# A change to a kernel

A Trainium2 kernel in raw Bass. Each change is traced through the code before it is run; then its result is given, and at the end why.

## The inputs

From the reference program:

~~~python
kernel_name = 'mk_recurrent_d1_jaxref_r8_f9bd36'
~~~

The reference program's inputs, by name, type and shape:

~~~text
L0_attn_x: float32 [1, 2048, 128]
L0_attn_w_qkv: float32 [3072, 128]
L0_attn_w_fproj: float32 [64, 32]
L0_attn_b_fproj: float32 [64]
L0_attn_w_out: float32 [128, 1024]
L0_attn_b_out: float32 [128]
L0_ffn_router_w: float32 [128, 64]
L0_ffn_router_b: float32 [64]
L0_ffn_w1: float32 [64, 128, 32]
L0_ffn_b1: float32 [64, 32]
L0_ffn_w2: float32 [64, 32, 128]
L0_ffn_b2: float32 [64, 128]
L0_ffn_sw1: float32 [2, 128, 256]
L0_ffn_sb1: float32 [2, 256]
L0_ffn_sw2: float32 [2, 256, 128]
L0_ffn_sb2: float32 [2, 128]
~~~

## The kernel

This version passes the check below. Parts that the changes do not touch are left out, as marked.

~~~python
from contextlib import ExitStack
import numpy as np
import concourse.bass as bass
from concourse import mybir
F32 = mybir.dt.float32
F32R = mybir.dt.float32r
F16 = mybir.dt.float16
U32 = mybir.dt.uint32
ALU = mybir.AluOpType
ACT = mybir.ActivationFunctionType
AX = mybir.AxisListType
RMAX = bass.bass_isa.ReduceOp.absmax
P = 128
N = 2048
D = 128
NT = N // P
H = 16
DH = 64
PAIRS = H // 2
QC = 512
NQ = N // QC
QT = QC // P
STEPS = N // (2 * P)
UNITS = 2 * NQ
PAIR_STEPS = UNITS * STEPS
PF = 4
KC = N // 512
LEAD = 3
WCOLS = 5 * DH
E = 64
TOPK = 8
HID = 2560
NB = HID // P
NBR = 2048 // P
EPS = 1e-5
SCALE = DH ** -0.5
VW = 2 * DH + 2
OW = 2 * DH + 1
DMA = 16
MOVES = 18
MAX_AT = 2
PROJ_AT = (0, 3, 7, 9)
ROT_AT = (1, 5, 8, 11)
V_AT = (15, 23)
SPLIT_AT = 24
def dve_low(L):
    return 512 if 2 <= L % (NQ * STEPS) < 17 else 384
# ... lines 48 to 69 left out
PRE = head_items() + max_items(0) + [("turn_max", 0)] + max_items(1)[:2 * (STEPS - MAX_AT)]
A1 = len(PRE) + sum(len(items(0, s, False)) for s in range(STEPS))
AP = sum(len(items(U, s, False)) for U in range(1, UNITS + 1) for s in range(STEPS))
def program(nc, x, w_head, wqkv_all, wf, bf, four, cos, sin, w_out, b_out, rw, rb, w1, b1, w2, b2, sb2,
            expand, eye, out):
    ctx = ExitStack()
    with ctx:
        def sb(name, shape, dt, where=ctx):
            return where.enter_context(nc.sbuf_tensor(name, shape, dt))
        def sem(name):
            return ctx.enter_context(nc.semaphore(name))
        gate = sb("gate", [P, NT, D], F32)
        xh16 = sb("xh16", [P, N], F16)
        xl16 = sb("xl16", [P, N], F16)
        cos_sb = sb("cos_sb", [P, N], F32)
        sin_sb = sb("sin_sb", [P, N], F32)
        fenc = sb("fenc", [P, N], F32)
        eye_sb = sb("eye_sb", [P, P], F32)
        bout_sb = sb("bout_sb", [P, D], F32)
        wmax = sb("wmax", [P, 4], F32)
        early = ExitStack()
        x_sb = sb("x_sb", [P, NT, D], F32, early)
        xn = sb("xn", [P, NT, D], F32, early)
        x_hi = sb("x_hi", [P, N], F32R, early)
        x_lo = sb("x_lo", [P, N], F32R, early)
        stats = sb("stats", [P, NT, 6], F32, early)
        mv = sb("mv", [P, NT, 2], F32, early)
        rs = sb("rs", [P, 4, NT], F32, early)
        wqkv_sb = sb("wqkv_sb", [P, 3 * H * DH], F32, early)
        four_sb = sb("four_sb", [32, N], F32, early)
        wf_sb = sb("wf_sb", [32, P], F32, early)
        bf_sb = sb("bf_sb", [P, 1], F32, early)
        rw_sb = sb("rw_sb", [P, E], F32, early)
        rw_hi = sb("rw_hi", [P, E], F32R, early)
        rw_lo = sb("rw_lo", [P, E], F32R, early)
        rb_sb = sb("rb_sb", [P, E], F32, early)
        logit = sb("logit", [P, NT, E], F32, early)
# ... lines 107 to 110 left out
        cwt = sb("cwt", [P, NT, 2, E], F32, early)
        cw = sb("cw", [P, N], F32R, early)
        ex_in = sb("ex_in", [P, NBR, P], F32, early)
        ex = sb("ex", [P, NBR, P], F32R, early)
        w1_sb = sb("w1_sb", [P, HID], F32, early)
        w1_hi = sb("w1_hi", [P, HID], F32R, early)
        w1_lo = sb("w1_lo", [P, HID], F32R, early)
        b1_sb = sb("b1_sb", [P, NB], F32, early)
        w2_sb = sb("w2_sb", [P, NB, D], F32, early)
        b2_sb = sb("b2_sb", [P, D], F32, early)
        b2_hi = sb("b2_hi", [P, D], F32R, early)
        b2_lo = sb("b2_lo", [P, D], F32R, early)
        sb2_sb = sb("sb2_sb", [P, 2], F32, early)
        sb2_sum = sb("sb2_sum", [P, 1], F32, early)
        act_h = sb("act_h", [P, 2, 512], F32, early)
        hid = sb("hid", [P, 2, 512], F32, early)
        gate_t = sb("gate_t", [P, 512], F32, early)
        early.close()
# ... lines 129 to 153 left out
        ps_s = ctx.enter_context(nc.psum_tensor("ps_s", [P, 2, 2, 512], F32))
        ps_a = ctx.enter_context(nc.psum_tensor("ps_a", [P, 2, 512], F32))
        ps_o = ctx.enter_context(nc.psum_tensor("ps_o", [P, 2, 512], F32))
        ld_again = sem("ld_again")
        ld_x, ld_mlp, ld_pos = sem("ld_x"), sem("ld_mlp"), sem("ld_pos")
        dve_seq = sem("dve_seq")
        var_ready, std_ready = sem("var_ready"), sem("std_ready")
        xn_ready, xt_ready, x_split = sem("xn_ready"), sem("xt_ready"), sem("x_split")
        fenc_ready = sem("fenc_ready")
        wmax_ready, wvall_ready = sem("wmax_ready"), sem("wvall_ready")
        logit_ready, shifted, exps = sem("logit_ready"), sem("shifted"), sem("exps")
        cw_tok, cw_turned, cw_ready = sem("cw_tok"), sem("cw_turned"), sem("cw_ready")
        h_ready, c_ready, sil_ready = sem("h_ready"), sem("c_ready"), sem("sil_ready")
        hid_ready, y_done = sem("hid_ready"), sem("y_done")
        gate_sil, gate_turned, gate_done = sem("gate_sil"), sem("gate_turned"), sem("gate_done")
        w_loaded, w_high, w_split = sem("w_loaded"), sem("w_high"), sem("w_split")
# ... lines 170 to 179 left out
        MLP_LOADS = 13
# ... lines 181 to 184 left out
        def _(sp):
            sp.dma_start(x_sb[:], x[0].rearrange("(t p) d -> p t d", p=P)).then_inc(ld_x, DMA)
            sp.dma_start(eye_sb[:], eye).then_inc(ld_x, DMA)
            for dst, src in ((rw_sb, rw), (rb_sb, rb), (wf_sb, wf), (bf_sb, bf), (four_sb, four),
                             (wqkv_sb, wqkv_all), (w1_sb, w1), (b1_sb, b1), (ex_in, expand), (w2_sb, w2),
                             (b2_sb, b2), (sb2_sb, sb2), (bout_sb, b_out)):
                sp.dma_start(dst[:], src).then_inc(ld_mlp, DMA)
            sp.dma_start(cos_sb[:], cos).then_inc(ld_pos, DMA)
            sp.dma_start(sin_sb[:], sin).then_inc(ld_pos, DMA)
            sp.wait_ge(gate_done, 4)
            sp.dma_start(w_in[:], w_head[0]).then_inc(w_loaded, DMA)
            def move(first, end, a, chunks):
                sp.wait_ge(lo_done, chunks + end)
                c = slice(first * 512, end * 512)
                for dst, src, p0 in ((qm1[a][0:DH, c], qk_hi, 0), (qm1[a][DH:P, c], qk_lo, 0),
                                     (km1[a][0:DH, c], qk_hi, DH), (km1[a][DH:P, c], qk_hi, DH),
                                     (qm2[a][0:DH, c], qk_hi, 0), (km2[a][0:DH, c], qk_lo, DH)):
                    sp.dma_start(dst.bitcast(F32), src[p0:p0 + DH, c].bitcast(F32)).then_inc(moved, DMA)
            def max_row(U, consumed):
                a, qc = (U // NQ) % 2, U % NQ
                sp.wait_ge(aux_free, consumed)
                for part in range(2):
                    sp.dma_start(qm2[a][DH + part:DH + part + 1, qc * QC:(qc + 1) * QC].bitcast(F32)
# ... lines 208 to 244 left out
            sp.wait_ge(pl_dve, PAIRS * PAIR_STEPS)
            sp.wait_ge(pl_pool, PAIRS * PAIR_STEPS)
            sp.dma_start(x_again, x[0].rearrange("(t p) d -> p t d", p=P)).then_inc(ld_again, DMA)
            for c in range(NQ):
                sp.wait_ge(fin, c + 1)
                sp.dma_start(out_v[:, QT * c:QT * c + QT, :], o_sb[:, QT * c:QT * c + QT, :]).then_inc(stored, DMA)
            sp.wait_ge(stored, NQ * DMA)
        @block.tensor
        def _(pe):
            mm = nc.tensor.matmul
            def mm3(dst, s_hi, s_lo, m_hi, m_lo, start=True, stop=True):
                mm(dst, s_hi, m_hi, start=start, stop=False)
                mm(dst, s_lo, m_hi, start=False, stop=False)
                return mm(dst, s_hi, m_lo, start=False, stop=stop)
            pe.wait_ge(ld_x, 2 * DMA)
            for c in range(4):
                pe.wait_ge(xn_ready, c + 1)
                for i in range(4):
                    last = nc.tensor.transpose(ps_s[:, c // 2, c % 2, i * P:(i + 1) * P], xn[:, 4 * c + i, :], eye_sb[:])
                last.then_inc(xt_ready, 1)
            pe.wait_ge(x_split, 4)
            pe.wait_ge(ld_mlp, MLP_LOADS * DMA)
            for c in range(4):
                mm(ps_s[:, c // 2, c % 2, :], wf_sb[:], four_sb[:, c * 512:(c + 1) * 512], start=True, stop=True)\
                    .then_inc(fenc_ready, 1)
            pe.wait_ge(dve_seq, 1)
            for i in range(NT):
                dst = ps_o[:, i // 8, (i % 8) * E:(i % 8 + 1) * E]
# ... lines 273 to 276 left out
            pe.wait_ge(cw_tok, 1)
            for c in range(4):
                if c >= 2:
                    pe.wait_ge(cw_ready, c - 1)
                for i in range(4):
                    last = nc.tensor.transpose(ps_a[:, c % 2, i * P:(i + 1) * P], cwt[:, 4 * c + i, :, :], eye_sb[:])
                last.then_inc(cw_turned, 1)
            pe.wait_ge(cw_ready, 4)
            with pe.Fori(0, 4) as tc:
                tok = bass.ts(tc, 512)
                def down(j):
                    if j < NBR:
                        pe.wait_ge(hid_ready, tc * NBR + (j + 1))
                    else:
                        pe.wait_ge(sil_ready, tc * NB + (j + 1))
                    mm(ps_o[:, 0, :], w2_sb[:, j, :], hid[:, j % 2, :], start=False, stop=(j == NB - 1))\
                        .then_inc(y_done, 1)
                mm(ps_o[:, 0, :], b2_hi[:], cw[:, tok], start=True, stop=False)
                mm(ps_o[:, 0, :], b2_lo[:], cw[:, tok], start=False, stop=False)
                for j in range(NB):
                    if j >= 2:
                        pe.wait_ge(sil_ready, tc * NB + (j - 1))
                    c = slice(j * P, (j + 1) * P)
                    mm3(ps_s[:, j % 2, 0, :], w1_hi[:, c], w1_lo[:, c], x_hi[:, tok], x_lo[:, tok]).then_inc(h_ready, 1)
                    if j < NBR:
                        mm(ps_s[:, j % 2, 1, :], ex[:, j, :], cw[:, tok], start=True, stop=True).then_inc(c_ready, 1)
                    if j >= 1:
                        down(j - 1)
                down(NB - 1)
                pe.wait_ge(gate_sil, tc + 1)
                for i in range(4):
                    last = nc.tensor.transpose(ps_a[:, 0, i * P:(i + 1) * P], gate_t[:, i * P:(i + 1) * P], eye_sb[:])
                last.then_inc(gate_turned, 1)
            pe.wait_ge(gate_done, 4)
            def aux(it, k, g, hn, wo_count, turned):
                kind, bank = it[0], k % 2
                dst = ps_a[:, bank, :]
                if k >= 2:
                    pe.wait_ge(aux_free, k - 1 + AP * g)
                if kind == "max":
                    _, U, qt, kc = it
                    a, qc = (U // NQ) % 2, U % NQ
                    if qc == 0 and qt == 0 and kc == 0:
                        pe.wait_ge(moved, DMA * MOVES * (U // NQ + 1) + 2 * DMA * MOVES * g)
                    q0 = qc * QC + qt * P
                    last = mm(dst, qm1[a][:, q0:q0 + P], km1[a][:, kc * 512:(kc + 1) * 512], start=True, stop=True)
                elif kind == "turn_max":
                    U = it[1]
                    pe.wait_ge(max_ready, U + 1 + UNITS * g)
                    last = mm(ps_a[0:QT, bank, 0:P], max_n[:, U % 2, :], eye_sb[:], start=True, stop=True)
                elif kind in ("proj", "rot"):
                    if it == ("proj", 0):
                        pe.wait_ge(w_split, hn + 1)
                    w = slice(0, P) if kind == "proj" else slice(P, 2 * P)
                    t = slice(it[1] * 512, (it[1] + 1) * 512)
                    last = mm3(dst, w_hi[:, w], w_lo[:, w], xh16[:, t], xl16[:, t])
                elif kind == "v":
                    for i in range(8):
                        t = slice((8 * it[1] + i) * P, (8 * it[1] + i + 1) * P)
                        last = mm3(dst[:, i * DH:(i + 1) * DH], xh16[:, t], xl16[:, t], w_hi[:, 2 * P:], w_lo[:, 2 * P:])
                elif kind == "turn_o":
                    pe.wait_ge(o_ready, NQ + it[1] + 1 + UNITS * g)
                    for i in range(QT):
                        last = nc.tensor.transpose(dst[:, i * P:(i + 1) * P], o_sb[:, QT * it[1] + i, :], eye_sb[:])
                else:
                    pe.wait_ge(aux_free, turned + AP * g)
                    pe.wait_ge(wo_loaded, wo_count)
                    for i in range(QT):
                        last = mm(dst[:, i * P:(i + 1) * P], ot_sb[:, i * P:(i + 1) * P], wo_sb[:], start=True, stop=True)
                last.then_inc(aux_ready, 1)
            def scores(L, i, g):
                U = L // STEPS
# ... lines 349 to 361 left out
            def times_v(L, n, g):
                U = L // STEPS
# ... lines 364 to 385 left out
            def unit(U, g, k, last):
                turned = 0
                for s in range(STEPS):
                    L = U * STEPS + s
# ... lines 390 to 421 left out
        def _(act):
            act.wait_ge(var_ready, 1)
            nc.scalar.activation(rs[:, 1, :], rs[:, 0, :], ACT.Sqrt).then_inc(std_ready, 1)
            act.wait_ge(shifted, 1)
            nc.scalar.activation(prob[:], logit[:], ACT.Exp).then_inc(exps, 1)
            act.wait_ge(cw_ready, 4)
            with act.Fori(0, 4) as tc:
                for j in range(NB):
                    act.wait_ge(h_ready, tc * NB + (j + 1))
                    if j < NBR:
                        if j >= 2:
                            act.wait_ge(hid_ready, tc * NBR + (j - 1))
                        dst = act_h[:, j % 2, :]
                    else:
                        act.wait_ge(y_done, tc * NB + (j - 1))
                        dst = hid[:, j % 2, :]
                    nc.scalar.activation(dst, ps_s[:, j % 2, 0, :], ACT.Silu, bias=b1_sb[:, j:j + 1]).then_inc(sil_ready, 1)
                act.wait_ge(y_done, tc * NB + NB)
                nc.scalar.activation(gate_t[:], ps_o[:, 0, :], ACT.Silu, bias=sb2_sum[:, 0:1]).then_inc(gate_sil, 1)
            act.wait_ge(gate_done, 4)
            def exp_step(L, g):
                act.wait_ge(s_ready, L + 1 + PAIR_STEPS * g)
                if L >= PF:
                    act.wait_ge(pl_dve, L - PF + 1 + PAIR_STEPS * g)
                    act.wait_ge(pl_pool, L - PF + 1 + PAIR_STEPS * g)
                if L >= 4:
                    act.wait_ge(pv_done, L - 3 + PAIR_STEPS * g)
                nc.scalar.activation(pf[:, L % PF, :].rearrange("p (i q) -> p i q", i=2), ps_s[:, L % 2, :, :],
                                     ACT.Exp, scale=SCALE)
                nc.scalar.activation(ph[:, L % 4, :].rearrange("p (i q) -> p i q", i=2), ps_s[:, L % 2, :, :],
                                     ACT.Exp, scale=SCALE).then_inc(probs_ready, 1)
            def high_part(c, hn, first):
                if c == 0 and not first:
                    act.wait_ge(moved, DMA * MOVES * hn)
# ... lines 456 to 462 left out
            def unit(U, g, last):
                for s in range(STEPS):
                    L = U * STEPS + s
# ... lines 466 to 484 left out
        def _(dve):
            V = nc.vector
            seq = [0]
            def link(ins):
                seq[0] += 1
                ins.then_inc(dve_seq, 1)
                dve.wait_ge(dve_seq, seq[0])
            dve.wait_ge(ld_mlp, MLP_LOADS * DMA)
            V.tensor_copy(rw_hi[:], rw_sb[:]).then_inc(w_high, 1)
            dve.wait_ge(w_high, 1)
            link(V.tensor_tensor(rw_lo[:], rw_sb[:], rw_hi[:].bitcast(F32), ALU.subtract))
            dve.wait_ge(ld_x, 2 * DMA)
            for i in range(NT):
                st = V.bn_stats(stats[:, i, :], x_sb[:, i, :])
# ... lines 499 to 501 left out
            link(st)
            V.tensor_scalar(rs[:, 0, :], mv[:, :, 1], EPS, None, ALU.add).then_inc(var_ready, 1)
            dve.wait_ge(std_ready, 1)
            link(V.reciprocal(rs[:, 2, :], rs[:, 1, :]))
# ... lines 506 to 509 left out
            for i in range(NT):
                ins = V.tensor_scalar(xn[:, i, :], x_sb[:, i, :], mv[:, i, 0:1], rs[:, 1, i:i + 1], ALU.subtract, ALU.mult)
                if i % 4 == 3:
                    ins.then_inc(xn_ready, 1)
            for c in range(4):
                dve.wait_ge(xt_ready, c + 1)
                t = slice(c * 512, (c + 1) * 512)
                link(V.tensor_copy(x_hi[:, t], ps_s[:, c // 2, c % 2, :]))
                V.tensor_tensor(x_lo[:, t], ps_s[:, c // 2, c % 2, :], x_hi[:, t].bitcast(F32), ALU.subtract)
                link(V.tensor_copy(xh16[:, t], ps_s[:, c // 2, c % 2, :]))
                V.tensor_tensor(xl16[:, t], ps_s[:, c // 2, c % 2, :], xh16[:, t], ALU.subtract).then_inc(x_split, 1)
            link(V.tensor_copy(w1_hi[:], w1_sb[:]))
            V.tensor_tensor(w1_lo[:], w1_sb[:], w1_hi[:].bitcast(F32), ALU.subtract)
            V.tensor_copy(ex[:], ex_in[:])
            link(V.tensor_copy(b2_hi[:], b2_sb[:]))
            V.tensor_tensor(b2_lo[:], b2_sb[:], b2_hi[:].bitcast(F32), ALU.subtract)
            V.tensor_tensor(sb2_sum[:], sb2_sb[:, 0:1], sb2_sb[:, 1:2], ALU.add)
            for c in range(4):
                dve.wait_ge(fenc_ready, c + 1)
                V.tensor_scalar(fenc[:, c * 512:(c + 1) * 512], ps_s[:, c // 2, c % 2, :], bf_sb[:, 0:1], None, ALU.add)
            V.tensor_reduce(wmax[:, 0:1], wqkv_sb[:], AX.X, ALU.max, apply_absolute_value=True).then_inc(wmax_ready, 1)
            dve.wait_ge(logit_ready, 1)
            for b in range(2):
                ins = V.tensor_tensor(logit[:, 8 * b:8 * b + 8, :], ps_o[:, b, :].rearrange("p (t e) -> p t e", t=8),
# ... lines 534 to 551 left out
            for i in range(2):
                ins = V.tensor_tensor(cwt[:, :, i, :], logit[:], rstat[:, 4, :].unsqueeze(2).to_broadcast([P, NT, E]), ALU.mult)
            ins.then_inc(cw_tok, 1)
            for c in range(4):
                dve.wait_ge(cw_turned, c + 1)
                t = slice(c * 512, (c + 1) * 512)
                link(V.tensor_copy(cw[:, t], ps_a[:, c % 2, :]))
                V.tensor_tensor(cw[E:, t], ps_a[E:, c % 2, :], cw[E:, t].bitcast(F32), ALU.subtract).then_inc(cw_ready, 1)
            with dve.Fori(0, 4) as tc:
                for j in range(NBR):
                    dve.wait_ge(sil_ready, tc * NB + (j + 1))
                    dve.wait_ge(c_ready, tc * NBR + (j + 1))
                    if j >= 2:
                        dve.wait_ge(y_done, tc * NB + (j - 1))
                    V.tensor_tensor(hid[:, j % 2, :], ps_s[:, j % 2, 1, :], act_h[:, j % 2, :], ALU.mult)\
                        .then_inc(hid_ready, 1)
                dve.wait_ge(gate_turned, tc + 1)
                V.tensor_copy(gate[:, bass.ts(tc, 4), :], ps_a[:, 0, :].rearrange("p (t d) -> p t d", t=4))\
                    .then_inc(gate_done, 1)
            dve.wait_ge(gate_done, 4)
            dve.wait_ge(ld_pos, 2 * DMA)
            dve.wait_ge(wvall_ready, 1)
# ... lines 574 to 577 left out
            def split_weights(hn):
                dve.wait_ge(w_loaded, DMA * (hn + 1))
                V.tensor_scalar(w_hi[:], w_in[:], wmax[:, 3:4], None, ALU.mult).then_inc(w_high, 1)
                dve.wait_ge(w_high, hn + 2)
                V.scalar_tensor_tensor(out=w_lo[:], in0=w_in[:], scalar=wmax[:, 3:4], in1=w_hi[:],
                                       op0=ALU.mult, op1=ALU.subtract).then_inc(w_split, 1)
            def combine_max(U, g, k):
                dve.wait_ge(aux_free, k)
                V.tensor_reduce(max_n[:, U % 2, :], max_p[:, U % 2, :, :], AX.X, ALU.max, negate=True).then_inc(max_ready, 1)
            def low_probs(L, g):
                dve.wait_ge(probs_ready, L + 1 + PAIR_STEPS * g)
                c = slice(0, dve_low(L))
                V.tensor_tensor(pl[:, L % 4, c], pf[:, L % PF, c], ph[:, L % 4, c], ALU.subtract).then_inc(pl_dve, 1)
            def aux(it, k, g, hn, first, vpar):
                kind = it[0]
# ... lines 593 to 597 left out
                elif kind == "turn_max":
                    U = it[1]
# ... lines 600 to 631 left out
            def unit(U, g, k, last):
                hd = U // NQ
                hn = hd + 1 + 2 * g
                for s in range(STEPS):
                    L = U * STEPS + s
# ... lines 637 to 671 left out
            for it in (("turn_o", NQ - 1), ("out_proj", NQ - 1)):
                aux(it, k, PAIRS - 1, 0, False, 0)
                k += 1
            dve.wait_ge(ld_again, DMA)
            dve.wait_ge(aux_free, k + AP * (PAIRS - 1))
            for c in range(NQ):
# ... lines 678 to 681 left out
                link(V.tensor_tensor(s_acc[:, t, :], s_acc[:, t, :], gate[:, t, :], ALU.mult))
                V.tensor_tensor(o_sb[:, t, :], s_acc[:, t, :], x_again[:, t, :], ALU.add).then_inc(fin, 1)
        @block.gpsimd
        def _(pool):
            G = nc.gpsimd
            pool.wait_ge(wmax_ready, 1)
            G.partition_all_reduce(wmax[:, 1:2], wmax[:, 0:1], P, RMAX).then_inc(wvall_ready, 1)
            pool.wait_ge(wvall_ready, 1)
            pool.wait_ge(gate_done, 4)
            for a in range(2):
                G.memset(km2[a][DH:DH + 2, :].bitcast(F32), 1.0).then_inc(const_ready, 1)
                pool.wait_ge(const_ready, 2 * a + 1)
                G.memset(v_sb[a][:, :, DH:DH + 1], 1.0).then_inc(const_ready, 1)
                pool.wait_ge(const_ready, 2 * a + 2)
            def rope_add(c, hn, k):
                pool.wait_ge(aux_free, k)
                G.tensor_tensor(turn2[:, c % 2, :], turn2[:, c % 2, :], fenc[:, c * 512:(c + 1) * 512], ALU.add).then_inc(rope_a, 1)
                pool.wait_ge(rope_a, 4 * hn + c + 1)
                G.tensor_tensor(turn1[:, c % 2, :], turn1[:, c % 2, :], turn2[:, c % 2, :], ALU.add).then_inc(rope_sum, 1)
            def low_part(c, hn):
                pool.wait_ge(hi_done, 4 * hn + c + 1)
                G.tensor_tensor(qk_lo[:, c * 512:(c + 1) * 512], turn1[:, c % 2, :],
                                qk_hi[:, c * 512:(c + 1) * 512].bitcast(F32), ALU.subtract).then_inc(lo_done, 1)
# ... lines 705 to 718 left out
            def unit(U, g, k, last):
# ... lines 720 to 723 left out
                for s in range(STEPS):
                    L = U * STEPS + s
# ... lines 726 to 759 left out
def constants():
    freqs = (10000.0 ** (-np.arange(0, DH, 2, dtype=np.float64) / DH)).astype(np.float32)
    pos = np.arange(N, dtype=np.float32)[:, None]
    ang = (pos * freqs).astype(np.float64)
    cos = np.repeat(np.cos(ang), 2, axis=1).T.astype(np.float32)
    sin = np.repeat(np.sin(ang), 2, axis=1).T.astype(np.float32)
    sin[:DH // 2] *= -1
    ff = (pos * np.arange(1, 17, dtype=np.float32)).astype(np.float64)
    four = np.concatenate([np.sin(ff), np.cos(ff)], axis=1).T.astype(np.float32)
    expand = np.zeros((P, NBR, P), np.float32)
    for j in range(NBR):
        for c in range(P):
            expand[4 * j + c // 32, j, c] = expand[E + 4 * j + c // 32, j, c] = 1
    return {"cos": np.concatenate([cos, cos]), "sin": np.concatenate([sin, sin]), "four": four,
            "expand": expand, "eye": np.eye(P, dtype=np.float32)}
def kernel(**inputs):
# ... lines 776 to 783 left out
    w1 = _np.concatenate([i["ffn_w1"].transpose(1, 0, 2).reshape(D, -1), i["ffn_sw1"].transpose(1, 0, 2).reshape(D, -1)], axis=1)
    b1 = _np.concatenate([i["ffn_b1"].reshape(-1), i["ffn_sb1"].reshape(-1)]).reshape(NB, P).T
    w2 = _np.concatenate([i["ffn_w2"].reshape(-1, D), i["ffn_sw2"].reshape(-1, D)]).reshape(NB, P, D).transpose(1, 0, 2)
    wf = i["attn_w_fproj"].T
    bf = i["attn_b_fproj"][:, None]
    c = constants()
    arrays = {
# ... lines 791 to 793 left out
        "b_out": _np.tile(i["attn_b_out"], (P, 1)), "rw": i["ffn_router_w"],
        "rb": _np.tile(i["ffn_router_b"], (P, 1)), "w1": w1, "b1": b1, "w2": w2,
# ... lines 796 to 799 left out
    args = [nc.dram_tensor(k, v.shape, _mybir.dt.from_np(v.dtype), kind="ExternalInput").ap() for k, v in arrays.items()]
    args.append(nc.dram_tensor("out", (1, N, D), _mybir.dt.float32, kind="ExternalOutput").ap())
# ... lines 802 to 805 left out
~~~

## The check

Each version is built for the chip and then run in the instruction-level simulator with its race detector on. The run must end, and the outputs must be finite and agree with the reference within bounds. A version can fail by a data race, a semaphore race, a deadlock, NaN or inf, wrong values, a read of memory that it has not written, or a refusal by the build. The simulator fills memory that was never written with NaN and refuses most reads of bytes that still belong to an earlier tile. The race detector takes semaphore waits and drains, with what follows from them, as order. Queue order serves between TensorE's matmuls and transposes, except in the row-tile case below; on another engine it does not order a compute instruction's write after an earlier compute instruction's read, whatever the distance. It also counts as data races, when nothing orders them, two engines on one PSUM bank and 32-partition quadrant, reads included; two matmuls from different row tiles of one tiling mode into one bank and quadrant; and two Pool instructions in which different Q7 cores both read or both write the same 16 partitions, the cores being counted from each operand's start partition. A wait on an engine's compute instruction covers its earlier compute instructions. Most reads of SBUF or PSUM bytes last written under another tensor's name are refused, padding included.

## Change 1, to the kernel above

~~~diff
--- before.py
+++ after.py
@@ -32,6 +32,9 @@
 HID = 2560
 NB = HID // P
 NBR = 2048 // P
+NBS = NB - NBR
+SHARED = NQ * NBS
+DOWN = 3
 EPS = 1e-5
 SCALE = DH ** -0.5
 VW = 2 * DH + 2
@@ -88,15 +91,11 @@
         bout_sb = sb("bout_sb", [P, D], F32)
         wmax = sb("wmax", [P, 4], F32)
         early = ExitStack()
-        x_sb = sb("x_sb", [P, NT, D], F32, early)
-        xn = sb("xn", [P, NT, D], F32, early)
         x_hi = sb("x_hi", [P, N], F32R, early)
         x_lo = sb("x_lo", [P, N], F32R, early)
         stats = sb("stats", [P, NT, 6], F32, early)
         mv = sb("mv", [P, NT, 2], F32, early)
         rs = sb("rs", [P, 4, NT], F32, early)
-        wqkv_sb = sb("wqkv_sb", [P, 3 * H * DH], F32, early)
-        four_sb = sb("four_sb", [32, N], F32, early)
         wf_sb = sb("wf_sb", [32, P], F32, early)
         bf_sb = sb("bf_sb", [P, 1], F32, early)
         rw_sb = sb("rw_sb", [P, E], F32, early)
@@ -108,23 +107,32 @@
         rest = sb("rest", [P, NT, E], F32, early)
         top = sb("top", [P, NT, TOPK], F32, early)
         rstat = sb("rstat", [P, 5, NT], F32, early)
-        cwt = sb("cwt", [P, NT, 2, E], F32, early)
         cw = sb("cw", [P, N], F32R, early)
-        ex_in = sb("ex_in", [P, NBR, P], F32, early)
         ex = sb("ex", [P, NBR, P], F32R, early)
-        w1_sb = sb("w1_sb", [P, HID], F32, early)
         w1_hi = sb("w1_hi", [P, HID], F32R, early)
         w1_lo = sb("w1_lo", [P, HID], F32R, early)
         b1_sb = sb("b1_sb", [P, NB], F32, early)
-        w2_sb = sb("w2_sb", [P, NB, D], F32, early)
+        w2_hi = sb("w2_hi", [P, HID], F32R, early)
+        w2_lo = sb("w2_lo", [P, HID], F32R, early)
         b2_sb = sb("b2_sb", [P, D], F32, early)
         b2_hi = sb("b2_hi", [P, D], F32R, early)
         b2_lo = sb("b2_lo", [P, D], F32R, early)
         sb2_sb = sb("sb2_sb", [P, 2], F32, early)
         sb2_sum = sb("sb2_sum", [P, 1], F32, early)
-        act_h = sb("act_h", [P, 2, 512], F32, early)
-        hid = sb("hid", [P, 2, 512], F32, early)
+        with ExitStack() as over:
+            ex_in = sb("ex_in", [P, NBR, P], F32, over)
+        hid = sb("hid", [P, 4, 512], F32, early)
         gate_t = sb("gate_t", [P, 512], F32, early)
+        with ExitStack() as over:
+            four_sb = sb("four_sb", [32, N], F32, over)
+        cwt = sb("cwt", [P, NT, 2, E], F32, early)
+        with ExitStack() as over:
+            xn = sb("xn", [P, NT, D], F32, over)
+            w1_sb = sb("w1_sb", [P, HID], F32, over)
+            w2_sb = sb("w2_sb", [P, HID], F32, over)
+        hid_hi = sb("hid_hi", [P, 4, 512], F32R, early)
+        hid_lo = sb("hid_lo", [P, 4, 512], F32R, early)
+        wqkv_sb = sb("wqkv_sb", [P, 3 * H * DH], F32, early)
         early.close()
         qm1 = [sb(f"qm1_{a}", [P, N], F32R) for a in range(2)]
         km1 = [sb(f"km1_{a}", [P, N], F32R) for a in range(2)]
@@ -152,19 +160,28 @@
         ot_sb = sb("ot_sb", [P, QC], F32)
         s_acc = sb("s_acc", [P, NT, D], F32)
         ps_s = ctx.enter_context(nc.psum_tensor("ps_s", [P, 2, 2, 512], F32))
+        with ExitStack() as over:
+            ps_y = over.enter_context(nc.psum_tensor("ps_y", [P, N], F32))
         ps_a = ctx.enter_context(nc.psum_tensor("ps_a", [P, 2, 512], F32))
         ps_o = ctx.enter_context(nc.psum_tensor("ps_o", [P, 2, 512], F32))
         ld_again = sem("ld_again")
-        ld_x, ld_mlp, ld_pos = sem("ld_x"), sem("ld_mlp"), sem("ld_pos")
+        ld_x = [sem(f"ld_x{c}") for c in range(4)]
+        ld_eye, ld_small, ld_w1, ld_w2, ld_ex = sem("ld_eye"), sem("ld_small"), sem("ld_w1"), sem("ld_w2"), sem("ld_ex")
+        ld_pos, ld_wqkv = sem("ld_pos"), sem("ld_wqkv")
         dve_seq = sem("dve_seq")
         var_ready, std_ready = sem("var_ready"), sem("std_ready")
-        xn_ready, xt_ready, x_split = sem("xn_ready"), sem("xt_ready"), sem("x_split")
-        fenc_ready = sem("fenc_ready")
+        xn_ready, xt_ready = sem("xn_ready"), sem("xt_ready")
+        x_high, x_split = sem("x_high"), sem("x_split")
+        rw_high, rw_split, b2_high, b2_split = sem("rw_high"), sem("rw_split"), sem("b2_high"), sem("b2_split")
+        mlp_high, mlp_split = sem("mlp_high"), sem("mlp_split")
+        ex_ready = sem("ex_ready")
+        fenc_ready, fenc_done = sem("fenc_ready"), sem("fenc_done")
         wmax_ready, wvall_ready = sem("wmax_ready"), sem("wvall_ready")
         logit_ready, shifted, exps = sem("logit_ready"), sem("shifted"), sem("exps")
-        cw_tok, cw_turned, cw_ready = sem("cw_tok"), sem("cw_turned"), sem("cw_ready")
+        cw_tok, cw_turned, cw_high, cw_ready = sem("cw_tok"), sem("cw_turned"), sem("cw_high"), sem("cw_ready")
         h_ready, c_ready, sil_ready = sem("h_ready"), sem("c_ready"), sem("sil_ready")
         hid_ready, y_done = sem("hid_ready"), sem("y_done")
+        high_shared, high_routed, low_ready = sem("high_shared"), sem("high_routed"), sem("low_ready")
         gate_sil, gate_turned, gate_done = sem("gate_sil"), sem("gate_turned"), sem("gate_done")
         w_loaded, w_high, w_split = sem("w_loaded"), sem("w_high"), sem("w_split")
         wo_loaded = sem("wo_loaded")
@@ -177,20 +194,26 @@
         pv_done, acc_copied = sem("pv_done"), sem("acc_copied")
         rec_ready, osum_ready, o_ready = sem("rec_ready"), sem("osum_ready"), sem("o_ready")
         const_ready, fin, stored = sem("const_ready"), sem("fin"), sem("stored")
-        MLP_LOADS = 13
+        SMALL = 8
         x_again = pf[:, 0:2, :].rearrange("p a (t d) -> p (a t) d", d=D)
         out_v = out[0].rearrange("(t p) d -> p t d", p=P)
         block = ctx.enter_context(nc.Block())
         @block.sync
         def _(sp):
-            sp.dma_start(x_sb[:], x[0].rearrange("(t p) d -> p t d", p=P)).then_inc(ld_x, DMA)
-            sp.dma_start(eye_sb[:], eye).then_inc(ld_x, DMA)
-            for dst, src in ((rw_sb, rw), (rb_sb, rb), (wf_sb, wf), (bf_sb, bf), (four_sb, four),
-                             (wqkv_sb, wqkv_all), (w1_sb, w1), (b1_sb, b1), (ex_in, expand), (w2_sb, w2),
-                             (b2_sb, b2), (sb2_sb, sb2), (bout_sb, b_out)):
-                sp.dma_start(dst[:], src).then_inc(ld_mlp, DMA)
-            sp.dma_start(cos_sb[:], cos).then_inc(ld_pos, DMA)
-            sp.dma_start(sin_sb[:], sin).then_inc(ld_pos, DMA)
+            x_v = x[0].rearrange("(t p) d -> p t d", p=P)
+            for c in range(4):
+                sp.dma_start(gate[:, 4 * c:4 * c + 4, :], x_v[:, 4 * c:4 * c + 4, :]).then_inc(ld_x[c], DMA)
+            sp.dma_start(eye_sb[:], eye).then_inc(ld_eye, DMA)
+            for dst, src in ((rw_sb, rw), (rb_sb, rb), (wf_sb, wf), (bf_sb, bf), (four_sb, four), (b1_sb, b1),
+                             (b2_sb, b2), (sb2_sb, sb2)):
+                sp.dma_start(dst[:], src).then_inc(ld_small, DMA)
+            sp.dma_start(w1_sb[:], w1).then_inc(ld_w1, DMA)
+            sp.dma_start(w2_sb[:], w2).then_inc(ld_w2, DMA)
+            sp.dma_start(ex_in[:], expand).then_inc(ld_ex, DMA)
+            for dst, src in ((cos_sb, cos), (sin_sb, sin), (bout_sb, b_out)):
+                sp.dma_start(dst[:], src).then_inc(ld_pos, DMA)
+            sp.wait_ge(mlp_split, 2)
+            sp.dma_start(wqkv_sb[:], wqkv_all).then_inc(ld_wqkv, DMA)
             sp.wait_ge(gate_done, 4)
             sp.dma_start(w_in[:], w_head[0]).then_inc(w_loaded, DMA)
             def move(first, end, a, chunks):
@@ -256,57 +279,95 @@
                 mm(dst, s_hi, m_hi, start=start, stop=False)
                 mm(dst, s_lo, m_hi, start=False, stop=False)
                 return mm(dst, s_hi, m_lo, start=False, stop=stop)
-            pe.wait_ge(ld_x, 2 * DMA)
+            pe.wait_ge(ld_eye, DMA)
             for c in range(4):
                 pe.wait_ge(xn_ready, c + 1)
                 for i in range(4):
-                    last = nc.tensor.transpose(ps_s[:, c // 2, c % 2, i * P:(i + 1) * P], xn[:, 4 * c + i, :], eye_sb[:])
+                    last = nc.tensor.transpose(ps_y[:, c * 512 + i * P:c * 512 + (i + 1) * P], xn[:, 4 * c + i, :], eye_sb[:])
                 last.then_inc(xt_ready, 1)
-            pe.wait_ge(x_split, 4)
-            pe.wait_ge(ld_mlp, MLP_LOADS * DMA)
-            for c in range(4):
-                mm(ps_s[:, c // 2, c % 2, :], wf_sb[:], four_sb[:, c * 512:(c + 1) * 512], start=True, stop=True)\
-                    .then_inc(fenc_ready, 1)
-            pe.wait_ge(dve_seq, 1)
+            pe.wait_ge(rw_split, 1)
             for i in range(NT):
-                dst = ps_o[:, i // 8, (i % 8) * E:(i % 8 + 1) * E]
+                if i % 4 == 0:
+                    pe.wait_ge(x_split, i // 4 + 1)
+                dst = ps_s[:, i // 8, 1, (i % 8) * E:(i % 8 + 1) * E]
                 t = slice(i * P, (i + 1) * P)
                 mm3(dst, x_hi[:, t], x_lo[:, t], rw_hi[:], rw_lo[:], stop=False)
                 last = mm(dst, x_lo[:, t], rw_lo[:], start=False, stop=True)
             last.then_inc(logit_ready, 1)
+            pe.wait_ge(ld_small, SMALL * DMA)
+            for c in range(4):
+                mm(ps_y[:, c * 512:(c + 1) * 512], wf_sb[:], four_sb[:, c * 512:(c + 1) * 512], start=True, stop=True)\
+                    .then_inc(fenc_ready, 1)
+            def up(tc, j, n):
+                if not (isinstance(n, int) and n < 2):
+                    pe.wait_ge(sil_ready, n - 1)
+                c = slice(j * P, (j + 1) * P)
+                tok = bass.ts(tc, 512)
+                mm3(ps_s[:, j % 2, 0, :], w1_hi[:, c], w1_lo[:, c], x_hi[:, tok], x_lo[:, tok]).then_inc(h_ready, 1)
+                if j < NBR:
+                    if not (isinstance(n, int) and n < SHARED + 2):
+                        pe.wait_ge(hid_ready, n - (SHARED + 1))
+                    mm(ps_s[:, j % 2, 1, :], ex[:, j, :], cw[:, tok], start=True, stop=True).then_inc(c_ready, 1)
+            def down(tc, j, n):
+                if isinstance(n, int) and n < SHARED and n % NBS == 0:
+                    pe.wait_ge(fenc_done, n // NBS + 1)
+                pe.wait_ge(low_ready, n + 1)
+                c = slice(j * P, (j + 1) * P)
+                mm3(ps_y[:, bass.ts(tc, 512)], w2_hi[:, c], w2_lo[:, c], hid_hi[:, j % 4, :], hid_lo[:, j % 4, :],
+                    start=(j == NBR), stop=(j == NBR - 1)).then_inc(y_done, 1)
+            def down_b2(tc):
+                mm(ps_y[:, bass.ts(tc, 512)], b2_hi[:], cw[:, bass.ts(tc, 512)], start=False, stop=False)
+                mm(ps_y[:, bass.ts(tc, 512)], b2_lo[:], cw[:, bass.ts(tc, 512)], start=False, stop=False)
+            def turn_gate(tc):
+                pe.wait_ge(gate_sil, tc + 1)
+                for i in range(4):
+                    last = mm(ps_y[:, bass.ds(tc * 512 + i * P, P)], gate_t[:, i * P:(i + 1) * P], eye_sb[:], start=True, stop=True)
+                last.then_inc(gate_turned, 1)
+            pe.wait_ge(mlp_split, 2)
+            pe.wait_ge(fenc_done, 4)
+            for i in range(NBS):
+                up(0, NBR + i, i)
+                if i >= DOWN:
+                    down(0, NBR + i - DOWN, i - DOWN)
+            with pe.Fori(0, NQ - 1) as t:
+                for i in range(NBS):
+                    up(t + 1, NBR + i, t * NBS + (NBS + i))
+                    if i < DOWN:
+                        down(t, NB - DOWN + i, t * NBS + (NBS + i - DOWN))
+                    else:
+                        down(t + 1, NBR + i - DOWN, t * NBS + (NBS + i - DOWN))
             pe.wait_ge(cw_tok, 1)
             for c in range(4):
                 if c >= 2:
                     pe.wait_ge(cw_ready, c - 1)
                 for i in range(4):
-                    last = nc.tensor.transpose(ps_a[:, c % 2, i * P:(i + 1) * P], cwt[:, 4 * c + i, :, :], eye_sb[:])
+                    last = nc.tensor.transpose(ps_s[:, c % 2, 1, i * P:(i + 1) * P], cwt[:, 4 * c + i, :, :], eye_sb[:])
                 last.then_inc(cw_turned, 1)
             pe.wait_ge(cw_ready, 4)
-            with pe.Fori(0, 4) as tc:
-                tok = bass.ts(tc, 512)
-                def down(j):
-                    if j < NBR:
-                        pe.wait_ge(hid_ready, tc * NBR + (j + 1))
+            pe.wait_ge(ex_ready, 1)
+            pe.wait_ge(b2_split, 1)
+            for j in range(NBR):
+                up(0, j, SHARED + j)
+                if j < DOWN:
+                    down(NQ - 1, NB - DOWN + j, SHARED - DOWN + j)
+                else:
+                    if j == DOWN:
+                        down_b2(0)
+                    down(0, j - DOWN, SHARED + j - DOWN)
+            with pe.Fori(0, NQ - 1) as t:
+                for j in range(NBR):
+                    up(t + 1, j, t * NBR + (SHARED + NBR + j))
+                    if j < DOWN:
+                        down(t, NBR - DOWN + j, t * NBR + (SHARED + NBR + j - DOWN))
                     else:
-                        pe.wait_ge(sil_ready, tc * NB + (j + 1))
-                    mm(ps_o[:, 0, :], w2_sb[:, j, :], hid[:, j % 2, :], start=False, stop=(j == NB - 1))\
-                        .then_inc(y_done, 1)
-                mm(ps_o[:, 0, :], b2_hi[:], cw[:, tok], start=True, stop=False)
-                mm(ps_o[:, 0, :], b2_lo[:], cw[:, tok], start=False, stop=False)
-                for j in range(NB):
-                    if j >= 2:
-                        pe.wait_ge(sil_ready, tc * NB + (j - 1))
-                    c = slice(j * P, (j + 1) * P)
-                    mm3(ps_s[:, j % 2, 0, :], w1_hi[:, c], w1_lo[:, c], x_hi[:, tok], x_lo[:, tok]).then_inc(h_ready, 1)
-                    if j < NBR:
-                        mm(ps_s[:, j % 2, 1, :], ex[:, j, :], cw[:, tok], start=True, stop=True).then_inc(c_ready, 1)
-                    if j >= 1:
-                        down(j - 1)
-                down(NB - 1)
-                pe.wait_ge(gate_sil, tc + 1)
-                for i in range(4):
-                    last = nc.tensor.transpose(ps_a[:, 0, i * P:(i + 1) * P], gate_t[:, i * P:(i + 1) * P], eye_sb[:])
-                last.then_inc(gate_turned, 1)
+                        if j == DOWN:
+                            down_b2(t + 1)
+                        down(t + 1, j - DOWN, t * NBR + (SHARED + NBR + j - DOWN))
+                    if j == 6:
+                        turn_gate(t)
+            for j in range(NBR - DOWN, NBR):
+                down(NQ - 1, j, SHARED + (NQ - 1) * NBR + j)
+            turn_gate(NQ - 1)
             pe.wait_ge(gate_done, 4)
             def aux(it, k, g, hn, wo_count, turned):
                 kind, bank = it[0], k % 2
@@ -422,22 +483,55 @@
         def _(act):
             act.wait_ge(var_ready, 1)
             nc.scalar.activation(rs[:, 1, :], rs[:, 0, :], ACT.Sqrt).then_inc(std_ready, 1)
+            act.wait_ge(ld_w1, DMA)
+            nc.scalar.activation(w1_hi[:], w1_sb[:], ACT.Copy).then_inc(mlp_high, 1)
+            act.wait_ge(ld_w2, DMA)
+            nc.scalar.activation(w2_hi[:], w2_sb[:], ACT.Copy).then_inc(mlp_high, 1)
+            for c in range(4):
+                act.wait_ge(xt_ready, c + 1)
+                t = slice(c * 512, (c + 1) * 512)
+                nc.scalar.activation(x_hi[:, t], ps_y[:, t], ACT.Copy).then_inc(x_high, 1)
+                nc.scalar.activation(xh16[:, t], ps_y[:, t], ACT.Copy).then_inc(x_high, 1)
+            act.wait_ge(ld_small, SMALL * DMA)
+            for c in range(4):
+                act.wait_ge(fenc_ready, c + 1)
+                nc.scalar.activation(fenc[:, c * 512:(c + 1) * 512], ps_y[:, c * 512:(c + 1) * 512], ACT.Identity,
+                                     bias=bf_sb[:, 0:1]).then_inc(fenc_done, 1)
             act.wait_ge(shifted, 1)
             nc.scalar.activation(prob[:], logit[:], ACT.Exp).then_inc(exps, 1)
-            act.wait_ge(cw_ready, 4)
-            with act.Fori(0, 4) as tc:
-                for j in range(NB):
-                    act.wait_ge(h_ready, tc * NB + (j + 1))
-                    if j < NBR:
-                        if j >= 2:
-                            act.wait_ge(hid_ready, tc * NBR + (j - 1))
-                        dst = act_h[:, j % 2, :]
-                    else:
-                        act.wait_ge(y_done, tc * NB + (j - 1))
-                        dst = hid[:, j % 2, :]
-                    nc.scalar.activation(dst, ps_s[:, j % 2, 0, :], ACT.Silu, bias=b1_sb[:, j:j + 1]).then_inc(sil_ready, 1)
-                act.wait_ge(y_done, tc * NB + NB)
-                nc.scalar.activation(gate_t[:], ps_o[:, 0, :], ACT.Silu, bias=sb2_sum[:, 0:1]).then_inc(gate_sil, 1)
+            def silu(j, n):
+                act.wait_ge(h_ready, n + 1)
+                if not (isinstance(n, int) and n < 4):
+                    act.wait_ge(low_ready, n - 3)
+                nc.scalar.activation(hid[:, j % 4, :], ps_s[:, j % 2, 0, :], ACT.Silu, bias=b1_sb[:, j:j + 1])\
+                    .then_inc(sil_ready, 1)
+            def high_hidden(j, n):
+                act.wait_ge(sil_ready, n + 1)
+                if not (isinstance(n, int) and n < 4):
+                    act.wait_ge(y_done, n - 3)
+                nc.scalar.activation(hid_hi[:, j % 4, :], hid[:, j % 4, :], ACT.Copy).then_inc(high_shared, 1)
+            def silu_gate(tc):
+                act.wait_ge(y_done, tc * NBR + (SHARED + NBR))
+                if not (isinstance(tc, int) and tc == 0):
+                    act.wait_ge(gate_turned, tc)
+                nc.scalar.activation(gate_t[:], ps_y[:, bass.ts(tc, 512)], ACT.Silu, bias=sb2_sum[:, 0:1]).then_inc(gate_sil, 1)
+            act.wait_ge(ex_ready, 1)
+            for i in range(NBS):
+                silu(NBR + i, i)
+                high_hidden(NBR + i, i)
+            with act.Fori(0, NQ - 1) as t:
+                for i in range(NBS):
+                    silu(NBR + i, t * NBS + (NBS + i))
+                    high_hidden(NBR + i, t * NBS + (NBS + i))
+            act.wait_ge(b2_split, 1)
+            for j in range(NBR):
+                silu(j, SHARED + j)
+            with act.Fori(0, NQ - 1) as t:
+                for j in range(NBR):
+                    silu(j, t * NBR + (SHARED + NBR + j))
+                    if j == 4:
+                        silu_gate(t)
+            silu_gate(NQ - 1)
             act.wait_ge(gate_done, 4)
             def exp_step(L, g):
                 act.wait_ge(s_ready, L + 1 + PAIR_STEPS * g)
@@ -489,13 +583,10 @@
                 seq[0] += 1
                 ins.then_inc(dve_seq, 1)
                 dve.wait_ge(dve_seq, seq[0])
-            dve.wait_ge(ld_mlp, MLP_LOADS * DMA)
-            V.tensor_copy(rw_hi[:], rw_sb[:]).then_inc(w_high, 1)
-            dve.wait_ge(w_high, 1)
-            link(V.tensor_tensor(rw_lo[:], rw_sb[:], rw_hi[:].bitcast(F32), ALU.subtract))
-            dve.wait_ge(ld_x, 2 * DMA)
             for i in range(NT):
-                st = V.bn_stats(stats[:, i, :], x_sb[:, i, :])
+                if i % 4 == 0:
+                    dve.wait_ge(ld_x[i // 4], DMA)
+                st = V.bn_stats(stats[:, i, :], gate[:, i, :])
             link(st)
             for i in range(NT):
                 st = V.bn_aggr(mv[:, i, :], stats[:, i, :])
@@ -508,29 +599,27 @@
             link(V.tensor_scalar(rs[:, 3, :], rs[:, 1, :], -0.5, 1.5, ALU.mult, ALU.add))
             link(V.tensor_tensor(rs[:, 1, :], rs[:, 3, :], rs[:, 2, :], ALU.mult))
             for i in range(NT):
-                ins = V.tensor_scalar(xn[:, i, :], x_sb[:, i, :], mv[:, i, 0:1], rs[:, 1, i:i + 1], ALU.subtract, ALU.mult)
+                ins = V.tensor_scalar(xn[:, i, :], gate[:, i, :], mv[:, i, 0:1], rs[:, 1, i:i + 1], ALU.subtract, ALU.mult)
                 if i % 4 == 3:
                     ins.then_inc(xn_ready, 1)
+            dve.wait_ge(ld_small, SMALL * DMA)
+            V.tensor_copy(rw_hi[:], rw_sb[:]).then_inc(rw_high, 1)
+            V.tensor_copy(b2_hi[:], b2_sb[:]).then_inc(b2_high, 1)
+            V.tensor_tensor(sb2_sum[:], sb2_sb[:, 0:1], sb2_sb[:, 1:2], ALU.add)
+            dve.wait_ge(rw_high, 1)
+            V.tensor_tensor(rw_lo[:], rw_sb[:], rw_hi[:].bitcast(F32), ALU.subtract).then_inc(rw_split, 1)
+            dve.wait_ge(b2_high, 1)
+            V.tensor_tensor(b2_lo[:], b2_sb[:], b2_hi[:].bitcast(F32), ALU.subtract).then_inc(b2_split, 1)
             for c in range(4):
-                dve.wait_ge(xt_ready, c + 1)
                 t = slice(c * 512, (c + 1) * 512)
-                link(V.tensor_copy(x_hi[:, t], ps_s[:, c // 2, c % 2, :]))
-                V.tensor_tensor(x_lo[:, t], ps_s[:, c // 2, c % 2, :], x_hi[:, t].bitcast(F32), ALU.subtract)
-                link(V.tensor_copy(xh16[:, t], ps_s[:, c // 2, c % 2, :]))
-                V.tensor_tensor(xl16[:, t], ps_s[:, c // 2, c % 2, :], xh16[:, t], ALU.subtract).then_inc(x_split, 1)
-            link(V.tensor_copy(w1_hi[:], w1_sb[:]))
-            V.tensor_tensor(w1_lo[:], w1_sb[:], w1_hi[:].bitcast(F32), ALU.subtract)
-            V.tensor_copy(ex[:], ex_in[:])
-            link(V.tensor_copy(b2_hi[:], b2_sb[:]))
-            V.tensor_tensor(b2_lo[:], b2_sb[:], b2_hi[:].bitcast(F32), ALU.subtract)
-            V.tensor_tensor(sb2_sum[:], sb2_sb[:, 0:1], sb2_sb[:, 1:2], ALU.add)
-            for c in range(4):
-                dve.wait_ge(fenc_ready, c + 1)
-                V.tensor_scalar(fenc[:, c * 512:(c + 1) * 512], ps_s[:, c // 2, c % 2, :], bf_sb[:, 0:1], None, ALU.add)
-            V.tensor_reduce(wmax[:, 0:1], wqkv_sb[:], AX.X, ALU.max, apply_absolute_value=True).then_inc(wmax_ready, 1)
+                dve.wait_ge(x_high, 2 * c + 2)
+                V.tensor_tensor(x_lo[:, t], ps_y[:, t], x_hi[:, t].bitcast(F32), ALU.subtract)
+                V.tensor_tensor(xl16[:, t], ps_y[:, t], xh16[:, t], ALU.subtract).then_inc(x_split, 1)
+            dve.wait_ge(ld_ex, DMA)
+            V.tensor_copy(ex[:], ex_in[:]).then_inc(ex_ready, 1)
             dve.wait_ge(logit_ready, 1)
             for b in range(2):
-                ins = V.tensor_tensor(logit[:, 8 * b:8 * b + 8, :], ps_o[:, b, :].rearrange("p (t e) -> p t e", t=8),
+                ins = V.tensor_tensor(logit[:, 8 * b:8 * b + 8, :], ps_s[:, b, 1, :].rearrange("p (t e) -> p t e", t=8),
                                       rb_sb[:].unsqueeze(1).to_broadcast([P, 8, E]), ALU.add)
             link(ins)
             link(V.tensor_reduce(rstat[:, 0, :], logit[:], AX.X, ALU.max))
@@ -549,27 +638,40 @@
             V.tensor_tensor(logit[:], prob[:], rest[:], ALU.subtract)
             link(V.tensor_reduce(rstat[:, 3, :], top[:], AX.X, ALU.add))
             link(V.reciprocal(rstat[:, 4, :], rstat[:, 3, :]))
+            dve.wait_ge(fenc_done, 4)
             for i in range(2):
                 ins = V.tensor_tensor(cwt[:, :, i, :], logit[:], rstat[:, 4, :].unsqueeze(2).to_broadcast([P, NT, E]), ALU.mult)
             ins.then_inc(cw_tok, 1)
             for c in range(4):
                 dve.wait_ge(cw_turned, c + 1)
                 t = slice(c * 512, (c + 1) * 512)
-                link(V.tensor_copy(cw[:, t], ps_a[:, c % 2, :]))
-                V.tensor_tensor(cw[E:, t], ps_a[E:, c % 2, :], cw[E:, t].bitcast(F32), ALU.subtract).then_inc(cw_ready, 1)
-            with dve.Fori(0, 4) as tc:
+                V.tensor_copy(cw[:, t], ps_s[:, c % 2, 1, :]).then_inc(cw_high, 1)
+                dve.wait_ge(cw_high, c + 1)
+                V.tensor_tensor(cw[E:, t], ps_s[E:, c % 2, 1, :], cw[E:, t].bitcast(F32), ALU.subtract).then_inc(cw_ready, 1)
+            dve.wait_ge(ld_wqkv, DMA)
+            V.tensor_reduce(wmax[:, 0:1], wqkv_sb[:], AX.X, ALU.max, apply_absolute_value=True).then_inc(wmax_ready, 1)
+            def weigh(j, n):
+                m = n - SHARED
+                dve.wait_ge(sil_ready, n + 1)
+                dve.wait_ge(c_ready, m + 1)
+                V.tensor_tensor(hid[:, j % 4, :], ps_s[:, j % 2, 1, :], hid[:, j % 4, :], ALU.mult).then_inc(hid_ready, 1)
+                dve.wait_ge(hid_ready, m + 1)
+                dve.wait_ge(y_done, n - 3)
+                V.tensor_copy(hid_hi[:, j % 4, :], hid[:, j % 4, :]).then_inc(high_routed, 1)
+            def keep_gate(tc):
+                dve.wait_ge(gate_turned, tc + 1)
+                V.tensor_copy(gate[:, bass.ts(tc, 4), :], ps_y[:, bass.ts(tc, 512)].rearrange("p (t d) -> p t d", t=4))\
+                    .then_inc(gate_done, 1)
+            for j in range(NBR):
+                weigh(j, SHARED + j)
+            with dve.Fori(0, NQ - 1) as t:
                 for j in range(NBR):
-                    dve.wait_ge(sil_ready, tc * NB + (j + 1))
-                    dve.wait_ge(c_ready, tc * NBR + (j + 1))
-                    if j >= 2:
-                        dve.wait_ge(y_done, tc * NB + (j - 1))
-                    V.tensor_tensor(hid[:, j % 2, :], ps_s[:, j % 2, 1, :], act_h[:, j % 2, :], ALU.mult)\
-                        .then_inc(hid_ready, 1)
-                dve.wait_ge(gate_turned, tc + 1)
-                V.tensor_copy(gate[:, bass.ts(tc, 4), :], ps_a[:, 0, :].rearrange("p (t d) -> p t d", t=4))\
-                    .then_inc(gate_done, 1)
+                    weigh(j, t * NBR + (SHARED + NBR + j))
+                    if j == 7:
+                        keep_gate(t)
+            keep_gate(NQ - 1)
             dve.wait_ge(gate_done, 4)
-            dve.wait_ge(ld_pos, 2 * DMA)
+            dve.wait_ge(ld_pos, 3 * DMA)
             dve.wait_ge(wvall_ready, 1)
             link(V.tensor_scalar(wmax[:, 2:3], wmax[:, 1:2], 2.0 ** -100, None, ALU.max))
             link(V.tensor_single_scalar(wmax[:, 2:3].bitcast(U32), wmax[:, 2:3].bitcast(U32), 0x7F800000, ALU.bitwise_and))
@@ -684,9 +786,24 @@
         @block.gpsimd
         def _(pool):
             G = nc.gpsimd
+            for i, (lo, w, hi) in enumerate(((w1_lo, w1_sb, w1_hi), (w2_lo, w2_sb, w2_hi))):
+                pool.wait_ge(mlp_high, i + 1)
+                G.tensor_tensor(lo[:], w[:], hi[:].bitcast(F32), ALU.subtract).then_inc(mlp_split, 1)
+            def low_hidden(j):
+                G.tensor_tensor(hid_lo[:, j % 4, :], hid[:, j % 4, :], hid_hi[:, j % 4, :].bitcast(F32), ALU.subtract)\
+                    .then_inc(low_ready, 1)
+            pool.wait_ge(mlp_split, 2)
+            with pool.Fori(0, NQ) as t:
+                for i in range(NBS):
+                    pool.wait_ge(high_shared, t * NBS + (i + 1))
+                    low_hidden(i)
             pool.wait_ge(wmax_ready, 1)
             G.partition_all_reduce(wmax[:, 1:2], wmax[:, 0:1], P, RMAX).then_inc(wvall_ready, 1)
             pool.wait_ge(wvall_ready, 1)
+            with pool.Fori(0, NQ) as t:
+                for j in range(NBR):
+                    pool.wait_ge(high_routed, t * NBR + (j + 1))
+                    low_hidden(j)
             pool.wait_ge(gate_done, 4)
             for a in range(2):
                 G.memset(km2[a][DH:DH + 2, :].bitcast(F32), 1.0).then_inc(const_ready, 1)
@@ -783,7 +900,7 @@
     w_head = _np.concatenate([w[0], w[1], w[0][:, swap], w[1][:, swap], w[2]], axis=1).transpose(0, 2, 1)
     w1 = _np.concatenate([i["ffn_w1"].transpose(1, 0, 2).reshape(D, -1), i["ffn_sw1"].transpose(1, 0, 2).reshape(D, -1)], axis=1)
     b1 = _np.concatenate([i["ffn_b1"].reshape(-1), i["ffn_sb1"].reshape(-1)]).reshape(NB, P).T
-    w2 = _np.concatenate([i["ffn_w2"].reshape(-1, D), i["ffn_sw2"].reshape(-1, D)]).reshape(NB, P, D).transpose(1, 0, 2)
+    w2 = _np.concatenate([i["ffn_w2"].reshape(-1, D), i["ffn_sw2"].reshape(-1, D)]).reshape(NB, P, D).transpose(1, 0, 2).reshape(P, HID)
     wf = i["attn_w_fproj"].T
     bf = i["attn_b_fproj"][:, None]
     c = constants()
~~~

### Trace

1. The diff in order.
- Constants `NBS` = 4, `SHARED` = 16, `DOWN` = 3.
- SBUF: `x_sb` and `act_h` go. `hid`, `gate_t`, `cwt`, `hid_hi`, `hid_lo` and `wqkv_sb` take bytes released by `over` tensors.
- PSUM: `ps_y` shares four banks with `ps_a` and `ps_o`.
- Semaphores: the loads are split; `rw_high`, `x_high`, `mlp_high`, `low_ready` and others are new.
- SP: x is loaded into `gate` in four parts; `wqkv_sb` loads after `mlp_split` 2.
- PE: logits go to `ps_s` banks 1 and 3, then shared and routed MLP loops with hi/lo down products.
- ACT: takes the high copies, `fenc`, `silu`, `high_hidden`, `silu_gate`.
- DVE: the router split uses `rw_high`; `weigh` and `keep_gate` are new.
- Pool: low parts of w1, w2 and hidden. Host: w2 is reshaped to [P, HID].

2. Overlays, offsets in KiB from the start of `ex_in`. `ex_in` 0-8 and `hid` 0-8; `gate_t` 8-10; `four_sb` and `cwt` 10-18; `xn` 18-26, `w1_sb` 26-36, `w2_sb` 36-46; over those, `hid_hi` 18-26, `hid_lo` 26-34, `wqkv_sb` 34-46. Does each new writer wait for the old readers?
- `hid`: ACT waits `ex_ready` 1, posted by the copy that reads `ex_in`.
- `cwt`: DVE waits `fenc_done` 4, behind `fenc_ready` 4 from PE's reads of `four_sb`.
- `hid_hi`: ACT has waited `xt_ready` 4.
- `hid_lo`: Pool waits `mlp_split` 2, itself behind `mlp_high`.
- `wqkv_sb`: SP waits `mlp_split` 2.
Every reader of the new names follows a write under that name. Clean.

3. `ps_y` fills banks 4 to 7. Can ACT and DVE read one bank together? ACT posts `x_high` twice per chunk, and DVE waits `2 * c + 2`: 2, 4, 6, 8. The fenc products overwrite `ps_y` after PE has passed `x_split` 4 (at i = 12). Logits lie in banks 1 and 3 while shared `up` uses banks 0 and 2. The cw transposes reuse 1 and 3 after `cw_tok`, which follows DVE's linked reads. That ordering holds.

4. Is DVE's late write of `gate` ordered after its own reads of x there? `xn_ready` 4 leads to `xt_ready` 4 on PE, to `x_high` on ACT, and back to a DVE wait.

5. Shared loop. n = 0: `silu` has no free wait, `high_hidden` waits `sil_ready` 1, Pool waits `high_shared` 1, PE `down` waits `low_ready` 1. n = 4 (t = 0, i = 0): `silu` waits `low_ready` 1, `high_hidden` waits `y_done` 1; PE issues down 0 at i = 3 of the prologue, before up(4). n = 15: `high_hidden` waits `y_done` 12; PE's last loop trip issues down n = 12, giving 13. The remaining three downs, 13 to 15, come in the routed prologue. No cycle.

6. Accumulation: `start=(j == NBR)` is down j = 16, once per token bank. Then 17 to 19, the two b2 products and 0 to 15 add to it. Each bank belongs to one token block, so no other start clears its bits before `turn_gate(tc)`.

7. Routed loop. n = 16, m = 0: `up` waits `sil_ready` 15, `weigh` waits `sil_ready` 17, `c_ready` 1, `hid_ready` 1, `y_done` 13. Middle, t = 1, j = 5: n = 53, `up` waits `sil_ready` 52 and `hid_ready` 36, and `weigh` waits `y_done` 50, which down n = 49 posts before up(53). Last, n = 79: `weigh` waits `y_done` 76, met by down n = 75 issued before up(79). `hid` slots are freed by `low_ready` n - 3, `hid_hi` and `hid_lo` by `y_done` n - 3.

8. Gate: `silu_gate(0)` waits `y_done` 32, down n = 31, issued at j = 2 of t = 0. PE turns at j = 6 after `gate_sil` 1; `keep_gate` follows weigh j = 7. ACT reaches the gate after silu j = 4, which needs nothing beyond up(4). The MLP ends with `gate_done` 4.

9. Loads: `ld_small` counts 8 transfers against SMALL = 8, `ld_pos` 3 against `3 * DMA`. Each of `ld_w1`, `ld_w2`, `ld_ex`, `ld_wqkv` has one transfer and one full wait. Pool waits `wmax_ready` before its routed loop, and DVE posts it before `weigh`, so no loop closes there.

10. Removed increments deserve a count. The old router split was `V.tensor_copy(rw_hi[:], rw_sb[:]).then_inc(w_high, 1)`. The new line posts `rw_high`. Does another user of `w_high` rely on that one? `split_weights` is printed and no hunk touches it: `V.tensor_scalar(w_hi[:], ...).then_inc(w_high, 1)` then `dve.wait_ge(w_high, hn + 2)`.

11. Before the change, at hn = 0: the router gives 1, the `w_hi` write gives 2, the wait asks for 2. At hn = 1: 3 against 3. The old total matched exactly. After: the first `w_hi` write raises `w_high` from 0 to 1 and DVE waits for 2. The next increment would come from the next `split_weights` on the same DVE queue, behind this wait.

12. Can the first call have another hn, or an unseen line supply the missing increment? The call and `aux` are partly left out. The first load is `w_head[0]`, with `w_loaded` = 16, which is `DMA * (hn + 1)` at hn = 0; PE's `proj` 0 waits `w_split` hn + 1 likewise. For any consecutive hn from 0 the count stays one short. A hidden extra increment would have made the old wait pass before `w_hi` was written, leaving `w_lo` reading it unordered in a version that passed. None of the added lines increments `w_high`.

13. Consequence: `w_lo` is not issued, `w_split` stays 0, PE stops at `pe.wait_ge(w_split, hn + 1)`, and ACT, Pool and SP then starve.

14. New operands: ACT writes F32R and F16 from SBUF or PSUM; Pool's subtract has only SBUF operands; VectorE's `weigh` takes one PSUM input. All are legal by the Trainium skill's PSUM access rules, under which only GpSimd and DMA are shut out of PSUM.

15. Weighing: the MLP rewrite orders its buffers and banks in every printed place. The one fault is the lost `w_high` increment, met on every schedule at the first head's weight split after the MLP ends. The forecast is that the run stops there with DVE waiting for ever.

Verdict before the run: it deadlocks (chance of passing: 3 in 100).

### Result

The version deadlocked.

~~~text
DeadlockException: Deadlock detected!
simulate(): machine quiescent with 69 timeline(s) still parked — deadlock:
  core 0 I-5711: parked on SemWait { wait: SyncWait { sync_type: semaphore, id: 156, ant_name: Some("rope_sum"), wait_mode: sem_ge_imm, wait_value: Some(1), wait_reg: None }, receive_overhead_ns: 8 }
  core 0 I-7175: parked on SemWait { wait: SyncWait { sync_type: semaphore, id: 149, ant_name: Some("w_high"), wait_mode: sem_ge_imm, wait_value: Some(2), wait_reg: None }, receive_overhead_ns: 7 }
[cut]
~~~

## Trying a fix

Steps 10 to 13 found this fault: I-7175 is the wait of `split_weights` on `w_high`, wanting 2 at hn = 0 with only 1 posted. I-5711, waiting for `rope_sum` 1, is starved behind it; the message is cut there. The wait must ask `hn + 1`, leaving `rw_high` separate.

~~~diff
--- before.py
+++ after.py
@@ -681,5 +681,5 @@
                 dve.wait_ge(w_loaded, DMA * (hn + 1))
                 V.tensor_scalar(w_hi[:], w_in[:], wmax[:, 3:4], None, ALU.mult).then_inc(w_high, 1)
-                dve.wait_ge(w_high, hn + 2)
+                dve.wait_ge(w_high, hn + 1)
                 V.scalar_tensor_tensor(out=w_lo[:], in0=w_in[:], scalar=wmax[:, 3:4], in1=w_hi[:],
                                        op0=ALU.mult, op1=ALU.subtract).then_inc(w_split, 1)
~~~

Each `split_weights` now posts one `w_high` and waits for exactly `hn + 1`, so `w_lo` still follows its own `w_hi`, and `w_split` can release PE. The remaining risk lies in the attention part, which the stop hid: its banks `ps_a` and `ps_o` were last written as `ps_y`, and a left-out read of unwritten bytes would be refused. The printed buffer orders hold, so a pass is likely. Chance of passing: 86 in 100.

The patched version passed the check.

The run confirms the corrected count and lets the program finish, with the orders the check tests holding throughout; on a chip it was not run. The patch cures the fault and gives up nothing of the change: `rw_high` stays separate, and `w_lo` still waits for its own `w_hi`. The path from `w_split` to the wait of I-5711 runs partly through left-out lines; that both waits pass once the `w_high` wait alone is changed bears out "starved behind it". For the check, no other printed wait needs mending.

## Why change 1 failed

The deciding rule is the code's arithmetic: a wait passes only when enough increments can arrive without it. The router copy's post on `w_high` protected these lines before the change, by making the counts match at each head. A chip would hang too (not run), since the Trainium skill's page on debugging hangs names unsatisfiable semaphore waits as a cause.

The trace in hindsight. Steps 10 and 11 decided it.

Step 1 is false where it says `gate_t` is among the tensors that "take bytes released by `over` tensors". `ex_in` is 8 KiB and `hid` covers all of it, so `gate_t` at 8-10 KiB reuses none, as step 2's own table shows.

Step 12 rested partly on left-out lines: the first call's hn was inferred. The printed wait value settles hn = 0. Step 13's starvation agrees with the other parked wait but is not shown by it. The patched version's pass, with one line changed, settles for the check the orders claimed in steps 2 to 9.

To carry over. When a change drops an increment or moves it to another semaphore, recount every remaining wait on the old one, including waits in functions that the diff does not touch whose constant offset counted the moved increment.
